# A change to a kernel

A Trainium2 kernel in raw Bass. Each change is traced through the code before it is run; then its result is given, and at the end why.

## The inputs

From the reference program:

~~~python
kernel_name = 'mk_gnn_ffn_d1_gnn_r32_635c2d'
~~~

The reference program's inputs, by name, type and shape:

~~~text
x: float32 [10000, 512]
src: int32 [5000]
dst: int32 [5000]
edge_type_2: int32 [5000]
L0_gnn_basis1: float32 [30, 512, 512]
L0_gnn_att1: float32 [2, 30]
L0_gnn_gate_w1: float32 [2, 512, 1]
L0_gnn_root1: float32 [512, 512]
L0_gnn_bias1: float32 [512]
L0_gnn_basis2: float32 [30, 512, 512]
L0_gnn_att2: float32 [2, 30]
L0_gnn_gate_w2: float32 [2, 512, 1]
L0_gnn_root2: float32 [512, 512]
L0_gnn_bias2: float32 [512]
L0_ffn_gate_w: float32 [8, 512]
L0_ffn_gate_b: float32 [8]
L0_ffn_sw1: float32 [2, 64, 512]
L0_ffn_sb1: float32 [2, 64]
L0_ffn_sw2: float32 [2, 512, 64]
L0_ffn_sb2: float32 [2, 512]
L0_ffn_rw1: float32 [8, 64, 512]
L0_ffn_rb1: float32 [8, 64]
L0_ffn_rw2: float32 [8, 512, 64]
L0_ffn_rb2: float32 [8, 512]
~~~

## The kernel

This version passes the check below. Parts that the changes do not touch are left out, as marked.

~~~python
import itertools
from contextlib import ExitStack
import concourse.bass as bass
from concourse import mybir
F32 = mybir.dt.float32
F32R = mybir.dt.float32r
I32 = mybir.dt.int32
I16 = mybir.dt.int16
BF16 = mybir.dt.bfloat16
ALU = mybir.AluOpType
ACT = mybir.ActivationFunctionType
AX_X = mybir.AxisListType.X
P = 128
EPS = 1e-5
class Pos:
    def __init__(self, k, i=None, step=0):
        self.k, self.i, self.step = k, i, step
    def __add__(self, n):
        return Pos(self.k + n, self.i, self.step)
    def times(self, a, b=0):
        c = a * self.k + b
        return c if self.i is None else self.i * (a * self.step) + c
# ... lines 23 to 25 left out
    def mod(self, n):
        assert self.step % n == 0
        return self.k % n
def wait(eng, sem, value):
    if not isinstance(value, int) or value > 0:
        eng.wait_ge(sem, value)
def gnn_moe_kernel(nc, x, src, dst, etype, basis, att, gate_w, root, bias,
                   moe_gate_wT, moe_gate_b, w1T, sb1, rb1, w2T, sb2, rb2, out):
    N, H = x.shape
    E = src.shape[0]
    KC = H // P
    QT = 4
    NB = basis[0].shape[0]
    R = att[0].shape[0]
    NE = rb1.shape[0]
    FH = w1T.shape[1]
    FC = FH // P
    NT = N // P + 1
    TAIL = N - P
    NG = NT // 2
    assert N % P and NT == 2 * NG + 1 and NT % 8 == 7
    PW = 2 * P
    NPAIR = (E + R * (PW - 1)) // PW
    ET = 2 * NPAIR
    assert NPAIR % 2 == 1
    ER, EC = 125, E // 125
    ISUB = 120 // NB
    BP = NB * ISUB
    BMAIN = BP // 16 * 16
    CS = P // 4
    EARLY = 28
    TURN_AT, REPEATS_AT, W_SPLIT_AT = 34, 42, [68, 64]
    ROOT2_AT, QUARTERS = 36, 4
    LEADS = {19: -4, 15: -3, 11: -2, 0: -1}
    TRASH = N
    NQ = N // (4 * P) + 1
    QLAST = 3
    LATE, LATE2 = 5, 11
    NA, NC = NT - LATE, NT - LATE2
# ... lines 65 to 67 left out
    SA, SB, SL, SC, SD, SE = "A", "B", "late A", "C", "D", "late C"
    FORMED = [0, 2]
    FW = 2 * P
    XW = H + 48
    STD, TOKEN, WHOLE, SHARES = H, H + 1, H + 8, H + 16
    CHAIN = [0, 1, 2, 3, 0, 2, 1, 3]
    UP_ORDER = [4, 5, 6, 7, 0, 1, 2, 3]
    KINDS = [(0, 2, 4), (3, 0, 3), (1, 2, 1), (1, 3, 6), (0, 1, 0), (2, 3, 2)]
    NKIND = 6
    HEAD = 3 * P
    KIND = FW + N
    XROWS = HEAD + NKIND * KIND
    NF = (N + NKIND * (FW - 1)) // FW
    FAR = 1.0e6
    LEAD_GROUPS = 5
    y1 = nc.dram_tensor("y1", (N + PW, H), F32, kind="Internal").ap()
    z = nc.dram_tensor("z", (N + PW, H), F32, kind="Internal").ap()
    records = nc.dram_tensor("records", (P * ET + P * EC, 2), I32, kind="Internal").ap()
    src_rows = nc.dram_tensor("src_rows", (ET, P), I16, kind="Internal").ap()
    sorted_rows = nc.dram_tensor("sorted_rows", (XROWS, XW), F32, kind="Internal").ap()
    w_dram = [nc.dram_tensor(f"w_dram{l}", (CS // 2, 4, 2 * R * ISUB, H), F32, kind="Internal").ap() for l in range(2)]
    ctx = ExitStack()
    with ctx:
# ... lines 91 to 100 left out
        def sb(name, shape, dt=F32):
            return place(name, shape, dt)[0]
# ... lines 103 to 105 left out
        before = sb("before", [P, P])
# ... lines 107 to 212 left out
        after = top[0]
# ... lines 214 to 269 left out
        bank = [ctx.enter_context(nc.psum_tensor(f"bank{i}", [P, 512], F32)) for i in range(8)]
        tpb, outb, wb, cnt = bank[0:2], bank[2:4], bank[4:6], bank[6]
        downb, turnb = wb, [*tpb, cnt]
        def sem(name):
            return ctx.enter_context(nc.semaphore(name))
# ... lines 275 to 283 left out
        s_chain = sem("vector_chain")
# ... lines 285 to 303 left out
        s_lo = sem("lo_written")
# ... lines 305 to 334 left out
        s_qag = sem("group_mean_and_variance")
        s_qrs = sem("group_rstd")
        s_stw = sem("expert_down_weights_loaded")
        s_stu = sem("expert_up_weights_loaded")
# ... lines 339 to 350 left out
        s_lgt = sem("logits_evacuated")
        s_lgx = sem("logits_by_token")
        s_l2 = sem("logits_shifted")
        s_ex = sem("exp_done")
        s_kind = sem("kinds_known")
        s_rank = sem("ranks_counted")
        s_qpos = sem("positions_of_group_known")
        s_pads = sem("rows_before_kinds_zeroed")
        s_token = sem("tokens_written")
# ... lines 360 to 379 left out
        s_ost = [sem(f"out_stored{i}") for i in range(4)]
        def wait_apart(eng, sem, value):
            wait(eng, sem, value)
            if not isinstance(value, int):
                eng.sem_inc(s_apart[0 if eng.engine == mybir.EngineType.DVE else 1], 1)
        def phase_of(S):
            for name, t0, t1 in ((SA, 0, NA), (SL, NA, NT), (SC, 0, NC), (SE, NC, NT)):
# ... lines 387 to 389 left out
        START = {SA: A0, SB: B0, SL: L0 - NA, SC: C0, SD: D0, SE: E0 - NC}
        NODES_BEFORE = {SA: 0, SL: 0, SC: NT, SE: NT}
        PAIRS_BEFORE = {SB: 0, SD: NPAIR}
        LAYER = {SA: 0, SB: 0, SL: 0, SC: 1, SD: 1, SE: 1}
        LAST = {SA: NA - 1, SC: NC - 1}
        STORES = [[(n // 2 + 1 - i) // 2 for i in range(2)] for n in (NA, NC)]
        def stored(i, layer):
            return 16 * sum(STORES[l][i] for l in range(layer + 1))
        def buffer_free(i, gg):
            return gg.div(2).times(16, 16 * (STORES[0][i] - (NG + 1) // 2) if gg.k > NG else 0)
# ... lines 400 to 407 left out
        class Pair:
            def __init__(self, phase, u):
# ... lines 410 to 415 left out
                self.own = 1 - u % 2
        def scattered(eng, layer):
            for j in range(2):
                eng.wait_ge(s_scat[j], 16 * NPAIR * (layer + 1))
        def pair_at(phase, u):
            return Pair(phase, u) if 0 <= u < NPAIR else None
# ... lines 422 to 426 left out
        def lead_in(st):
# ... lines 428 to 430 left out
            return None
        def walk(eng, phase, step):
            stop = CS
            for t in range(8):
                step(Step(phase, Pos(t)))
            with eng.Fori(1, stop // 8) as i:
                for k in range(8):
                    step(Step(phase, Pos(k, i, 8)))
# ... lines 439 to 441 left out
        LATE_DMAS = (LATE + 1) // 2
        def chunk_end(layer):
            return 2 * (CS - FORMED[layer])
# ... lines 445 to 456 left out
        late2_steps = [Step(SE, Pos(t)) for t in range(NC, NT)]
        LATE2_PAIRS = range(NC // 2, NG)
        def late2_buffer(g):
            k = (g - NC // 2) % 4
            return (yout[:, k % 2, :, :], k) if k < 2 else ((xn_a, late_out)[k - 2][:, :, :], k)
        def late2_added(eng):
            for k in range(5):
                eng.wait_ge(s_late2[k], 16 * (len(LATE2_PAIRS[k::4]) if k < 4 else 1))
        LAST_E = len(late2_steps) - 1
        LATE2_GROUP = NC * P // (QT * P)
        def is_tail(st):
            return st.t.i is None and st.t.k == NT - 1
        def tiles_of(q):
            return QLAST if q == NQ - 1 else QT
        def q_rows(table, q):
            if q == NQ - 1:
                return table[N - QLAST * P:N, :].rearrange("(p j) d -> p j d", j=QLAST)
            return table[0:QT * P * (NQ - 1), :].rearrange("(q p j) d -> q p j d", p=P, j=QT)[q]
        def group_of_pick(i):
            return min(NQ - 1, (i + 5) // 2)
        PICKS_FROM = [sum(group_of_pick(i) <= q for i in range(NF)) for q in range(NQ)]
        def exists(i):
            return i < NF
        def group_at(i, offset):
            q = (i + offset) // 2
            return q if (i + offset) % 2 == 0 and LEAD_GROUPS <= q < NQ else None
        def turned_in_slot(i):
            return group_at(i, 10)
        def routed_in_slot(i):
            return group_at(i, 9)
        def ranked_in_slot(i):
            q = (i + 8) // 2
            return q if i % 2 == 0 and q < NQ else None
        def picked_in_slot(i):
            if ranked_in_slot(i) is not None:
                return [t for t in (i + 3, i + 4) if t < NF]
            return [i + 4] if i > 2 * NQ - 10 and i + 4 < NF else []
        def rank_bank(q):
            return cnt if q < LEAD_GROUPS - 1 else bank[7]
        TURNS = [("a", 0), ("b", 0), ("x", 0)]
        for slot in range(NF):
            q = turned_in_slot(slot)
            TURNS += [(0, q), (1, q)] if q is not None else []
            TURNS += [("g", slot)]
            TURNS += [("a", slot + 1), ("b", slot + 1)] if slot + 1 < NF else []
            TURNS += [(2, q), (3, q)] if q is not None else []
            TURNS += [("x", slot + 1)] if slot + 1 < NF else []
        PLACE = {turn: n for n, turn in enumerate(TURNS)}
        def turn_bank(part, n):
            if (part, n) in PLACE:
                return turnb[PLACE[part, n] % 3]
            return outb[part % 2]
        def wait_turn_bank(eng, part, n):
            if (part, n) not in PLACE:
                wait(eng, s_qtf, KC * n + part - 1)
                return
            place_ = PLACE[part, n]
            if place_ < 3:
                eng.wait_ge(s_lo, 2 * (NT + ET))
                return
            part, n = TURNS[place_ - 3]
            if part == "g":
                eng.wait_ge(s_grl, n + 1)
            elif part == "x":
                eng.wait_ge(s_cwt, n + 1)
            elif part in ("a", "b"):
                eng.wait_ge(s_flo, 2 * n + (1 if part == "a" else 2))
            else:
                eng.wait_ge(s_qtf, KC * n + part + 1)
        def routed_bank(j):
            return outb[0][:, j * FW:(j + 1) * FW]
        shared_bank = outb[1][:, 0:FW]
        def out_bank(st):
            return (wb if st.phase == SE else outb)[st.T.mod(2)]
        block = ctx.enter_context(nc.Block())
        @block.sync
        def _(sp):
            def load_pair(phase, g):
                gg = g + (NG + 1) * LAYER[phase]
                tiles = 1 if g.i is None and g.k == NG else 2
                table = x if phase == SA else y1
                sp.dma_start(xin[:, gg.mod(4), 0:tiles, :], pair_rows(table, g, tiles)).then_inc(s_xin[gg.mod(4)], 16)
            def load_basis(layer, c):
                cg, u = c + CS * layer, c.div(2)
                rows = basis[layer].rearrange("b (s i) o -> (b s) i o", s=ISUB)\
                    .rearrange("p (u j c) o -> c p u j o", j=4, c=2)[c.mod(2)]
                for q in (slice(0, BMAIN), slice(BMAIN, BP)):
                    if u.i is None:
                        source = rows[q, u.k]
                    else:
                        source = rows[q, bass.ds(u.times(1), 1)].rearrange("p u j o -> p (u j) o")
                    sp.dma_start(basis_t[q, cg.mod(2), :, :], source).then_inc(s_bin[cg.mod(2)], 16)
            def store_w(layer, u):
                ug = u + CS // 2 * layer
                wait(sp, s_wv, ug.times(1, 1))
                for j in range(4):
                    if u.i is None:
                        dst_rows = w_dram[layer][u.k, j]
                    else:
                        dst_rows = w_dram[layer][bass.ds(u.times(1), 1), j].rearrange("u m o -> (u m) o")
                    sp.dma_start(dst_rows, wevac[32 * j:32 * j + 2 * R * ISUB, ug.mod(2), :]).then_inc(s_wst[ug.mod(2)], 16)
            def step(st):
                if st.phase == SC and st.t.i is None and st.t.k == 0:
                    scattered(sp, 0)
                    for g in range(4):
                        sp.wait_ge(s_norm, min(NT, 2 * (NG - 3 + g) + 2))
                        load_pair(SC, Pos(g))
# ... lines 564 to 715 left out
        def _(pool):
# ... lines 717 to 886 left out
            scattered(pool, 1)
            def add_late2(g):
                rows, k = late2_buffer(g)
                pool.wait_ge(s_y, NT + 2 * g + 2)
                pool.dma_start(pair_rows(z, Pos(g), 2), rows, accum_op=ALU.add).then_inc(s_late2[k], 16)
            def group_rstd(q):
                s, n = q % 2, tiles_of(q)
                v, r, m = qvar[:, s, 0:n], qrstd[:, s, 0:n], qnmr[:, s, 0:n]
                pool.wait_ge(s_qag, QT * q + n)
                wait(pool, s_qn, QT * (q - 1))
                pool.tensor_scalar(v, qmv[:, s, 0:n, 1], EPS, None, ALU.add).then_inc(s_qrs, 1)
                pool.wait_ge(s_qrs, 3 * q + 1)
                pool.tensor_tensor(r, v, minus_half[:, 0:n], ALU.pow).then_inc(s_qrs, 1)
                pool.wait_ge(s_qrs, 3 * q + 2)
                pool.tensor_tensor(m, qmv[:, s, 0:n, 0], r, ALU.mult).then_inc(s_qrs, 1)
                pool.wait_ge(s_qrs, 3 * q + 3)
                pool.tensor_scalar(m, m, -1.0, None, ALU.mult).then_inc(s_qst, 1)
            def group_extras(q):
                s, n = q % 2, tiles_of(q)
                high, low = (stage[q % 4][:, 0:n, SHARES + 3 * NR2 - 2 + k] for k in range(2))
                mean = qmv[:, s, 0:n, 0]
                if q < 4:
                    pool.wait_ge(s_qs, 1)
                pool.tensor_tensor(stage[q % 4][:, 0:n, STD], qvar[:, s, 0:n], qrstd[:, s, 0:n], ALU.mult).then_inc(s_qx, 1)
                pool.tensor_copy(high.bitcast(F32R), mean).then_inc(s_qx, 1)
                pool.wait_ge(s_qx, 3 * q + 2)
                pool.tensor_tensor(low, mean, high, ALU.subtract).then_inc(s_qx, 1)
            def add_z(q):
                if q == LATE2_GROUP:
                    late2_added(pool)
                pool.wait_ge(s_zin[q % 4], 16 * (q // 4 + 1))
                pool.dma_start(stage[q % 4][:, 0:tiles_of(q), 0:H], q_rows(z, q),
                               accum_op=ALU.add).then_inc(s_zadd[q % 4], 16)
            def sort_rows(q):
                s, n = q % 2, tiles_of(q)
                pool.wait_ge(s_qpos, q + 1)
                tokens = stage[q % 4][:, 0:n, TOKEN]
                if q == NQ - 1:
                    pool.tensor_copy(tokens, token_last[:]).then_inc(s_token, 1)
                else:
                    pool.tensor_scalar(tokens, token_base[:], float(QT * P * q), None, ALU.add).then_inc(s_token, 1)
                pool.wait_ge(s_token, q + 1)
                pool.wait_ge(s_qx, 3 * q + 3)
                for j in range(n):
                    pool.indirect_dma_start(out=sorted_rows, in_=stage[q % 4][:, j, :], in_offset=None,
                                            out_offset=bass.IndirectOffsetOnAxis(ap=pos[:, q % 4, j:j + 1], axis=0))\
                        .then_inc(s_sorted[q % 4], 16)
            def rows_of_tile(i):
                pool.wait_ge(s_pick, i + 1)
                pool.wait_ge(s_xt[i % 4], 16 * (i // 4 + 1))
                pool.tensor_tensor(hidden_part[:], pick[:, i, 4:5], pick[:, i, 0:1], ALU.subtract).then_inc(s_rows, 1)
                pool.wait_ge(s_rows, 4 * i + 1)
                pool.tensor_scalar(far_row[:], row_index[:], hidden_part[:, 0:1], FAR, ALU.is_lt,
                                   ALU.mult).then_inc(s_rows, 1)
                pool.wait_ge(s_rows, 4 * i + 2)
                pool.tensor_tensor(far_row[:], xt[i % 4][:, :, TOKEN], far_row[:], ALU.add).then_inc(s_rows, 1)
                pool.wait_ge(s_rows, 4 * i + 3)
                pool.tensor_copy(out_row[:, i % 4, :], far_row[:]).then_inc(s_rows, 1)
            def store_tile(i):
                pool.wait_ge(s_rows, 4 * i + 4)
                for j in range(2):
                    pool.wait_ge(s_oe, 2 * i + j + 1)
                    pool.indirect_dma_start(out=out, in_=xt[i % 4][:, j, 0:H], in_offset=None,
                                            out_offset=bass.IndirectOffsetOnAxis(ap=out_row[:, i % 4, j:j + 1], axis=0),
                                            bounds_check=N - 1, oob_is_err=False).then_inc(s_ost[i % 4], 16)
            for q in range(4):
                add_z(q)
            add_late2(LATE2_PAIRS[0])
            add_late2(LATE2_PAIRS[1])
            group_rstd(0)
            group_extras(0)
            add_late2(LATE2_PAIRS[2])
            add_late2(LATE2_PAIRS[3])
            group_rstd(1)
            group_extras(1)
            add_late2(LATE2_PAIRS[4])
            group_rstd(2)
            group_extras(2)
            pool.wait_ge(s_y, 2 * NT)
            pool.dma_start(z[TAIL + again:N, :], scratch[again:P, :], accum_op=ALU.add).then_inc(s_late2[-1], 16)
            sort_rows(0)
            group_rstd(3)
            group_extras(3)
            sort_rows(1)
            add_z(4)
            sort_rows(2)
            add_z(5)
            group_rstd(4)
            group_extras(4)
            sort_rows(3)
            add_z(6)
            rows_of_tile(0)
            group_rstd(5)
            for i in range(NF):
                q = ranked_in_slot(i)
                if q is not None and q > 4:
                    group_extras(q)
                if i:
                    store_tile(i - 1)
                if exists(i + 1):
                    rows_of_tile(i + 1)
                if group_at(i, 14) is not None and group_at(i, 14) > 6:
                    add_z(group_at(i, 14))
                if q is not None:
                    sort_rows(q)
                if group_at(i, 11) is not None and group_at(i, 11) > 5:
                    group_rstd(group_at(i, 11))
            store_tile(NF - 1)
        @block.scalar
        def _(act):
            act.wait_ge(s_root[0], 16)
            act.activation(root1h[:], stage0[:], ACT.Copy).then_inc(s_rooth, 1)
            def norm(st):
                par, j = st.gg.mod(4), st.t.mod(2)
                wait(act, s_stat, st.gg.times(1, 1))
                if st.phase == SL and st.t.k < NA + 2:
                    wait(act, s_tp, st.t.k - 1)
                else:
                    wait(act, s_tp, st.T.times(1, -1))
                act.activation(xn_a[:, st.t.mod(2), :], xin[:, par, j, :], ACT.Identity,
                               bias=nmr[:, par, j:j + 1], scale=rstd[:, par, j:j + 1]).then_inc(s_norm, 1)
            def hi(st):
                wait(act, s_tp, st.T.times(1, 1))
                wait(act, s_mm, st.T.times(1, -1))
                s = st.T.mod(2)
                f = ACT.Relu if st.layer else ACT.Copy
                act.activation(th_a[:, s, :], tpb[s][:], f).then_inc(s_hi, 1)
            def edge_hi(pr):
                for b in range(2):
                    wait(act, s_tp, pr.T + b + 1)
                    wait(act, s_mm, pr.T - 2)
                    act.activation(th[pr.own][:, b, :], tpb[(pr.T + b) % 2][:], ACT.Copy).then_inc(s_hi, 1)
            def edge_xn(pr):
                for e in (pr.e, pr.e + 1):
                    s = e % 4
                    wait(act, s_el, e - 3)
                    if pr.phase == SB:
                        wait(act, s_est, pr.U + 1)
# ... lines 1025 to 1055 left out
            def expert_hi(n):
                act.wait_ge(*((s_stw, 16) if n < FC else (s_stu, 32)))
                m = slice(512 * n, 512 * n + 512)
                if n < FC:
                    o, i = (t[:].rearrange("p k f -> p (k f)")[:, m] for t in (w2h, stage_w2))
                elif n == FC:
                    o, i = w1sh[:], stage_w1s[:]
                else:
                    slot = UP_ORDER[n - FC - 1]
                    o, i = w1qh[:, :, slot, :], stage_w1q[:, :, CHAIN[slot], :]
                act.activation(o, i, ACT.Copy).then_inc(s_ewh, 1)
# ... lines 1067 to 1119 left out
            for u in range(NPAIR):
                pair_step(SD, u)
            def q_norm(q):
                s = q % 2
                act.wait_ge(s_qst, q + 1)
                for j in range(tiles_of(q)):
                    rows = stage[q % 4][:, j, 0:H]
                    act.activation(rows, rows, ACT.Identity, bias=qnmr[:, s, j:j + 1],
                                   scale=qrstd[:, s, j:j + 1]).then_inc(s_qn, 1)
            def q_full(q, k):
                n = tiles_of(q) * P
                act.wait_ge(s_qtp, KC * q + k + 1)
                if k == 0:
                    wait(act, s_lg, q)
                act.activation(tfull[:, k, 0:n], turn_bank(k, q)[:, 0:n], ACT.Copy).then_inc(s_qtf, 1)
            def q_logits(q):
                n = tiles_of(q) * P
                act.wait_ge(s_lg, q + 1)
                wait(act, s_lgx, q)
                act.activation(lgt[:, 0:n], bank[7][:, 0:n], ACT.Identity, bias=gbias[:, 0:1]).then_inc(s_lgt, 1)
            def q_exp(q):
                n = tiles_of(q)
                act.wait_ge(s_l2, q + 1)
                act.activation(ex[:, :, 0:n, :], lg2[:, :, 0:n, :], ACT.Exp).then_inc(s_ex, 1)
            def f_hi(i, part):
                h = 0 if part == "a" else 1
                act.wait_ge(s_turn, 3 * i + h + 1)
                wait(act, s_ups, i - 1)
                act.activation(tth[:, i % 2, 2 * h:2 * h + 2, :].rearrange("p k t -> p (k t)"), turn_bank(part, i)[:],
                               ACT.Copy).then_inc(s_fhi, 1)
            def f_shares(i):
                act.wait_ge(s_turn, 3 * i + 3)
                wait(act, s_dn, 2 * (i - 1))
                act.activation(cwt[:, i % 2, :], turn_bank("x", i)[:, 0:FW], ACT.Copy).then_inc(s_cwt, 1)
            def gelu_routed(i):
                act.wait_ge(s_upr, i + 1)
                wait(act, s_gturn, i)
                act.activation(gelr[:].rearrange("p j f -> p (j f)"), outb[0][:], ACT.Gelu).then_inc(s_ger, 1)
            def gelu_shared(i):
                act.wait_ge(s_ups, i + 1)
                wait(act, s_gl, i)
                act.activation(gels[:], shared_bank, ACT.Gelu, bias=b1[:, 0:1]).then_inc(s_ges, 1)
            def shared_hi(i):
                act.wait_ge(s_ges, i + 1)
                wait(act, s_dn, 2 * i)
                act.activation(gsh[:], gels[:], ACT.Copy).then_inc(s_gh, 1)
            def routed_hi(i):
                act.wait_ge(s_gturn, i + 1)
                wait(act, s_dn, 2 * i)
                act.activation(grh[:].rearrange("p c t -> p (c t)"), turn_bank("g", i)[:], ACT.Copy).then_inc(s_grh, 1)
            for i in range(len(late2_steps)):
                if i + 1 < len(late2_steps):
                    hi(late2_steps[i + 1])
                if i == 0:
                    message(Pair(SD, NPAIR - 1), 1)
                if i < FC:
                    expert_hi(i)
                if i >= 2:
                    expert_hi(FC + i - 2)
                if i == 9:
                    q_norm(0)
            for k in range(KC):
                q_full(0, k)
            q_norm(1)
            q_logits(0)
            for k in range(KC):
                q_full(1, k)
            q_exp(0)
            q_norm(2)
            for q in range(1, 4):
                q_logits(q)
                if q < 3:
                    for k in range(KC):
                        q_full(q + 1, k)
                q_exp(q)
                if q == 1:
                    q_norm(3)
            q_norm(4)
            for part in ("a", "b"):
                f_hi(0, part)
            f_shares(0)
            for k in range(KC):
                q_full(4, k)
            q_logits(4)
            q_exp(4)
            q_norm(5)
            for i in range(NF):
                q_turn, q_route = turned_in_slot(i), routed_in_slot(i)
                gelu_routed(i)
                if q_turn is not None:
                    q_full(q_turn, 0)
                    q_full(q_turn, 1)
                if q_route is not None:
                    q_logits(q_route)
                gelu_shared(i)
                shared_hi(i)
                routed_hi(i)
                if exists(i + 1):
                    f_hi(i + 1, "a")
                    f_hi(i + 1, "b")
                if q_turn is not None:
                    q_full(q_turn, 2)
                    q_full(q_turn, 3)
                if exists(i + 1):
                    f_shares(i + 1)
                if q_route is not None:
                    q_exp(q_route)
                q = group_at(i, 11)
                if q is not None and q > 5:
                    q_norm(q)
        @block.tensor
        def _(pe):
            def product(out_ap, hi_t, lo_t, hi_m, lo_m, ks, start=True, stop=True):
                ks = list(ks)
                for k in ks:
                    for a, b in ((hi_t, hi_m), (lo_t, hi_m), (hi_t, lo_m)):
                        first = start and k == ks[0] and a is hi_t and b is hi_m
                        last = stop and k == ks[-1] and b is lo_m
                        ins = pe.matmul(out_ap, a(k), b(k), start=first, stop=last)
                return ins
            pe.wait_ge(s_const, 1)
            pe.wait_ge(s_cnt, 1)
            pe.matmul(cnt[0:ER, 0:1], before[0:ER, 0:ER], e_scan[:, EC - 1:EC], start=True, stop=True)
            pe.matmul(cnt[:, 1:2], ones[0:ER, :], e_scan[:, EC - 1:EC], start=True, stop=True).then_inc(s_cnt, 1)
# ... lines 1244 to 1340 left out
            def q_transpose(q, k):
                n = tiles_of(q)
                if k == 0:
                    pe.wait_ge(s_qn, QT * q + n)
                wait_turn_bank(pe, k, q)
                for j in range(n):
                    ins = pe.transpose(turn_bank(k, q)[:, j * P:(j + 1) * P], stage[q % 4][:, j, k * P:(k + 1) * P], ident[:])
                ins.then_inc(s_qtp, 1)
            def logits(q):
                pe.wait_ge(s_qtf, KC * q + KC)
                wait(pe, s_l2, q)
                if q >= LEAD_GROUPS:
                    pe.wait_ge(s_qpos, q)
                n = tiles_of(q) * P
                for k in range(KC):
                    ins = pe.matmul(bank[7][32 * k:32 * k + 32, 0:n], gwp[:, k, :], tfull[:, k, 0:n],
                                    start=True, stop=True, tile_position=(0, 32 * k))
                ins.then_inc(s_lg, 1)
            def logits_by_token(q):
                pe.wait_ge(s_lgt, q + 1)
                for j in range(tiles_of(q)):
                    ins = pe.transpose(bank[7][:, j * P:(j + 1) * P], lgt[:, j * P:(j + 1) * P], ident[:])
                ins.then_inc(s_lgx, 1)
            def count_ranks(q):
                pe.wait_ge(s_kind, q + 1)
                wait(pe, s_qpos, q)
                o = rank_bank(q)[:, 0:QT * NKIND]
                pe.matmul(o, before16[:], is_kind[:, 3:3 + QT, :].rearrange("p j b -> p (j b)"), start=True, stop=False)
                for k in range(3):
                    pe.matmul(o, ones16[:], is_kind[:, k:k + QT, :].rearrange("p j b -> p (j b)"), start=False, stop=k == 2)
                for j in range(QT):
                    ins = pe.matmul(rank_bank(q)[:, QT * NKIND:(QT + 1) * NKIND], ones16[:], is_kind[:, 3 + j, :],
                                    start=j == 0, stop=j == QT - 1)
                ins.then_inc(s_rank, 1)
# ... lines 1375 to 1389 left out
            def up_routed(i, j, slot):
                cols = slice(j * P, (j + 1) * P)
                if j == 0:
                    pe.wait_ge(s_flo, 2 * i + 2)
                    pe.wait_ge(s_cwt, i + 1)
                    if i:
                        pe.wait_ge(s_ger, i)
                    else:
                        pe.wait_ge(s_qtf, KC * LEAD_GROUPS)
                def w(t):
                    return lambda k: t[:, k, bass.ds(slot, 2), :].rearrange("p c f -> p (c f)")
                product(routed_bank(j), lambda k: tth[:, i % 2, k, cols], lambda k: ttl[:, i % 2, k, cols], w(w1qh), w(w1ql),
                        range(KC), stop=False)
                return pe.matmul(routed_bank(j), cwt[:, i % 2, cols], b1r[:, bass.ds(slot, 2), :].rearrange("p c f -> p (c f)"),
                                 start=False, stop=True)
            def up_shared(i):
                wait(pe, s_ges, i)
                product(shared_bank, lambda k: w1sh[:, k, :], lambda k: w1sl[:, k, :],
                        lambda k: tth[:, i % 2, k, :], lambda k: ttl[:, i % 2, k, :], range(KC)).then_inc(s_ups, 1)
            def turn_hidden(i):
                pe.wait_ge(s_gs, 2 * i + 2)
                wait_turn_bank(pe, "g", i)
                b = turn_bank("g", i)
                for c, j in itertools.product(range(2), range(2)):
                    ins = pe.transpose(b[:, c * FW + j * P:c * FW + (j + 1) * P], gelr[:, j, c * P:(c + 1) * P], ident[:])
                ins.then_inc(s_gturn, 1)
            def down_first(i, j):
                if i:
                    pe.wait_ge(s_oe, 2 * (i - 1) + j + 1)
                elif j == 0:
                    pe.wait_ge(s_y, 2 * NT)
                cols = slice(j * P, (j + 1) * P)
                pe.matmul(downb[j][:], cwt[:, i % 2, cols], b2r[:], start=True, stop=False)
                pe.wait_ge(s_gl, i + 1)
                product(downb[j][:], lambda k: gsh[:, cols], lambda k: gsl[:, cols], lambda k: w2h[:, k, :], lambda k: w2l[:, k, :],
                        [0], start=False, stop=False)
            def down_routed(i, j, chunks):
                pe.wait_ge(s_grl, i + 1)
                cols = slice(j * P, (j + 1) * P)
                def w(t):
                    return lambda k: t[:, bass.ds(chunks[k], 1), :].rearrange("p c d -> p (c d)")
                product(downb[j][:], lambda k: grh[:, k, cols], lambda k: grl[:, k, cols], w(w2h), w(w2l), range(2),
                        start=False).then_inc(s_dn, 1)
            def late2_step(e):
                st = late2_steps[e]
                if not is_tail(st):
                    transpose(Step(SE, st.t + 1))
                multiply(st)
            def turn_group(q):
                for k in range(KC):
                    q_transpose(q, k)
            for e in range(LAST_E):
                late2_step(e)
            pe.wait_ge(s_msg, 2 * ET)
            turn_group(0)
            late2_step(LAST_E)
            pe.wait_ge(s_qs, 1)
            logits(0)
            turn_group(1)
            logits_by_token(0)
            logits(1)
            turn_group(2)
            count_ranks(0)
            logits_by_token(1)
            logits(2)
            turn_group(3)
            count_ranks(1)
            logits_by_token(2)
            logits(3)
            count_ranks(2)
            logits_by_token(3)
            for part in ("a", "b", "x"):
                turn_tile(0, part)
            turn_group(4)
            count_ranks(3)
            logits(4)
            logits_by_token(4)
            pe.wait_ge(s_ewl, FC + 1 + len(CHAIN))
            def picked(i):
                pe.wait_ge(s_pick, i + 1)
                tops = (len(CHAIN) - 2, FC - 1, FC - 1)
                return [pe.value_load(pick_int[0:1, i, c:c + 1], min_val=int(c > 1), max_val=tops[c - 1]) for c in (1, 2, 3)]
            chosen = picked(0)
            for i in range(NF):
                q_turn, q_route, q_rank = turned_in_slot(i), routed_in_slot(i), ranked_in_slot(i)
                slot, chunks = chosen[0], chosen[1:]
                for j in range(2):
                    ins = up_routed(i, j, slot)
                ins.then_inc(s_upr, 1)
                if q_rank is not None:
                    count_ranks(q_rank)
                if q_turn is not None:
                    q_transpose(q_turn, 0)
                    q_transpose(q_turn, 1)
                if q_route is not None:
                    logits(q_route)
                up_shared(i)
                turn_hidden(i)
                if exists(i + 1):
                    turn_tile(i + 1, "a")
                    turn_tile(i + 1, "b")
                if q_route is not None:
                    logits_by_token(q_route)
                for j in range(2):
                    down_first(i, j)
                if q_turn is not None:
                    q_transpose(q_turn, 2)
                    q_transpose(q_turn, 3)
                down_routed(i, 0, chunks)
                if exists(i + 1):
                    turn_tile(i + 1, "x")
                    chosen = picked(i + 1)
                down_routed(i, 1, chunks)
        @block.vector
        def _(dve):
            chained = [0]
            def link(ins):
                chained[0] += 1
                ins.then_inc(s_chain, 1)
                dve.wait_ge(s_chain, chained[0])
            def count_relation():
                dve.wait_ge(s_edges, 48)
# ... lines 1512 to 1572 left out
            def y_out(st):
                wait(dve, s_mm, st.T.times(1, 1))
                apart = is_tail(st)
                if st.phase == SE and st.g.k - 4 in LATE2_PAIRS and not apart:
                    dve.wait_ge(s_late2[0], 16)
                elif st.t.mod(2) == 0 and not apart and (st.phase != SE or late2_buffer(st.g.k)[1] < 2):
# ... lines 1579 to 1634 left out
            def expert_lo(n):
                dve.wait_ge(s_ewh, n + 1)
                m = slice(512 * n, 512 * n + 512)
                if n < FC:
                    o, i, h = (t[:].rearrange("p k f -> p (k f)")[:, m] for t in (w2l, stage_w2, w2h))
                elif n == FC:
                    o, i, h = w1sl[:], stage_w1s[:], w1sh[:]
                else:
                    slot = UP_ORDER[n - FC - 1]
                    o, i, h = w1ql[:, :, slot, :], stage_w1q[:, :, CHAIN[slot], :], w1qh[:, :, slot, :]
                dve.tensor_tensor(o, i, h.bitcast(F32), ALU.subtract).then_inc(s_ewl, 1)
# ... lines 1646 to 1734 left out
            for u in range(NPAIR):
                pair_step(SD, u)
            def bias_rows():
                dve.wait_ge(s_sm2, 16 * (3 + 2 + 5))
                first = b1r[:, 0:4, :].rearrange("p c f -> p (c f)")
                link(dve.tensor_copy(first, b2lo[:]))
                for k in range(2):
                    link(dve.tensor_tensor(b2lo[:], b2lo[:], first.bitcast(F32), ALU.subtract))
                link(dve.scalar_tensor_tensor(out=first, in0=b2lo[:], scalar=lo_row[:, 0:1], in1=first.bitcast(F32),
                                              op0=ALU.mult, op1=ALU.add))
                halves = b1r[:, 0:4, :].rearrange("p (a c) f -> p c a f", c=2)
                for k in range(2):
                    dve.tensor_copy(b1r[:, 4 + 2 * k:6 + 2 * k, :], halves[:, k, :, :].bitcast(F32))
                link(dve.tensor_copy(b2r[:], b2[:]))
                link(dve.tensor_tensor(b2lo[:], b2[:], b2r[:].bitcast(F32), ALU.subtract))
                link(dve.tensor_tensor(b2lo[:], b2lo[:], b2r[:].bitcast(F32), ALU.subtract))
                link(dve.scalar_tensor_tensor(out=b2r[:], in0=b2lo[:], scalar=lo_row[:, 0:1], in1=b2r[:].bitcast(F32),
                                              op0=ALU.mult, op1=ALU.add))
            def router_tiles():
                scattered(dve, 1)
                dve.wait_ge(s_sm2, 16 * (3 + 2 + 5))
                dve.tensor_copy(before16[:], before[:])
                dve.tensor_copy(ones16[:], ones[:])
                dve.memset(is_kind[:], 0.0)
                dve.memset(topv[:], 3.0e38)
                dve.memset(gwp[:, :, NE:32], 0.0)
                for t in stage:
                    dve.memset(t[:, :, H:SHARES], 0.0)
                for t in stage:
                    ins = dve.memset(t[:, :, SHARES:XW], 0.0)
                link(ins)
                dve.tensor_copy(gwp[:, :, 0:NE], gw[:])
                for t, k in itertools.product(stage, range(2)):
                    ins = dve.memset(t[:, :, SHARES + k * NR2 + NE:SHARES + (k + 1) * NR2], 1.0)
                ins.then_inc(s_qs, 1)
            def q_stats(q, js):
                s, n = q % 2, tiles_of(q)
                for j in js:
                    if j >= n:
                        continue
                    if j == 0:
                        dve.wait_ge(s_zadd[q % 4], 16 * (q // 4 + 1))
                    dve.bn_stats(qbn[:, s, j, :], stage[q % 4][:, j, 0:H]).then_inc(s_qbn, 1)
                if js[-1] == QT - 1:
                    dve.wait_ge(s_qbn, QT * q + n)
                    wait(dve, s_qx, 3 * (q - 1))
                    for j in range(n):
                        dve.bn_aggr(qmv[:, s, j, :], qbn[:, s, j, :]).then_inc(s_qag, 1)
            def route_a(q):
                n = tiles_of(q)
                dve.wait_ge(s_lgx, q + 1)
                parts = bank[7][:, 0:n * P].rearrange("p (j k e) -> p j e k", k=KC, e=32)[:, :, 0:NE, :]
                link(dve.tensor_reduce(lg[:, 0, 0:n, :], parts, AX_X, ALU.add))
                for j in range(n):
                    ins = dve.max(mx8[:, j, :], lg[:, 0, j, :])
                link(ins)
                link(dve.tensor_copy(topv[:, 0:n, 0:2], mx8[:, 0:n, 0:2]))
                for j in range(n):
                    ins = dve.match_replace(lg[:, 1, j, :], topv[:, j, :], lg[:, 0, j, :], -1.0e30)
                link(ins)
                wait(dve, s_ex, q)
                highest = mx8[:, 0:n, 0:1].rearrange("p (a j) e -> p a j e", a=1).to_broadcast([P, 2, n, NE])
                dve.tensor_tensor(lg2[:, :, 0:n, :], lg[:, :, 0:n, :], highest, ALU.subtract).then_inc(s_l2, 1)
            def route_b(q):
                n = tiles_of(q)
                dve.wait_ge(s_ex, q + 1)
                dve.tensor_tensor(kept[:, 0:n, :], ex[:, 0, 0:n, :], ex[:, 1, 0:n, :], ALU.subtract)
                link(dve.tensor_reduce(sm[:, 0:n], ex[:, 0, 0:n, :], AX_X, ALU.add))
                link(dve.reciprocal(rc[:, 0:n], sm[:, 0:n]))
                shares = stage[q % 4][:, 0:n, :]
                whole, low = shares[:, :, WHOLE:WHOLE + NE], shares[:, :, SHARES + 2 * NR2:SHARES + 2 * NR2 + NE]
                high = shares[:, :, SHARES:SHARES + 2 * NR2].rearrange("p j (k e) -> p j k e", k=2)[:, :, :, 0:NE]
                link(dve.tensor_tensor(whole, kept[:, 0:n, :],
                                       rc[:, 0:n].rearrange("p (j a) -> p j a", a=1).to_broadcast([P, n, NE]), ALU.mult))
                link(dve.tensor_copy(high.bitcast(F32R), whole.rearrange("p j (k e) -> p j k e", k=1).to_broadcast([P, n, 2, NE])))
                dve.tensor_tensor(low, whole, high[:, :, 0, :], ALU.subtract)
            def sort_kinds(q):
                n = tiles_of(q)
                wait(dve, s_rank, q)
                whole = stage[q % 4][:, 0:n, WHOLE:WHOLE + NE]
                kind = is_kind[:, 3:3 + n, :]
                if n < QT:
                    link(dve.memset(is_kind[:, 3 + n:3 + QT, :], 0.0))
                link(dve.tensor_reduce(held[:, 0:n, :], whole.rearrange("p j (c t) -> p j c t", t=2), AX_X, ALU.add))
                left = held[:, 0:n, 0:2].rearrange("p j (a b) -> p j a b", b=1).to_broadcast([P, n, 2, 2])
                right = held[:, 0:n, 2:4].rearrange("p j (a b) -> p j a b", a=1).to_broadcast([P, n, 2, 2])
                dve.tensor_tensor(kind[:, :, 0:4].rearrange("p j (a b) -> p j a b", a=2), left, right, ALU.logical_and)
                link(dve.tensor_reduce(half[:, 0:n, :], held[:, 0:n, :].rearrange("p j (h t) -> p j h t", t=2), AX_X, ALU.add))
                ins = link(dve.tensor_scalar(kind[:, :, 4], half[:, 0:n, 1], 0.0, None, ALU.is_equal))
                ins = dve.scalar_tensor_tensor(out=kind[:, :, 5], in0=half[:, 0:n, 0], scalar=0.0, in1=kind[:, :, 4],
                                               op0=ALU.is_equal, op1=ALU.is_gt)
                if q == NQ - 1:
                    link(ins)
                    ins = dve.tensor_tensor(kind, kind, valid[:].rearrange("p (j a) -> p j a", a=1).to_broadcast([P, n, NKIND]),
                                            ALU.mult)
                ins.then_inc(s_kind, 1)
            def positions(q):
                s, n = q % 2, tiles_of(q)
                dve.wait_ge(s_rank, q + 1)
                wait(dve, s_sorted[q % 4], 16 * QT * (q // 4))
                before_q = lim[:, (q + 1) % 2, :, :] if q else lim_base[:]
                o = rank_bank(q)[:, 0:n * NKIND].rearrange("p (j b) -> p j b", b=NKIND)
                counted = rank_bank(q)[:, QT * NKIND:(QT + 1) * NKIND].rearrange("p (a b) -> p a b", a=1)
                first = before_q[:, 0:1, :].to_broadcast([P, n, NKIND])
                dve.tensor_tensor(lim[:, s, :, :], counted.to_broadcast([P, 2, NKIND]), before_q, ALU.add)
                link(dve.tensor_tensor(rank[:, 0:n, :], o, first, ALU.add))
                link(dve.tensor_tensor(rank[:, 0:n, :], rank[:, 0:n, :], is_kind[:, 3:3 + n, :], ALU.mult))
                link(dve.tensor_reduce(posf[:, 0:n], rank[:, 0:n, :], AX_X, ALU.add))
                if q == NQ - 1:
                    link(dve.scalar_tensor_tensor(out=again_row[:], in0=valid[:], scalar=0.5, in1=again_row[:],
                                                  op0=ALU.is_lt, op1=ALU.mult))
                    link(dve.tensor_tensor(posf[:, 0:n], posf[:, 0:n], again_row[:], ALU.add))
                dve.tensor_scalar(pos[:, q % 4, 0:n], posf[:, 0:n], float(FW), None, ALU.add).then_inc(s_qpos, 1)
            def pick_tile(i):
                q = group_of_pick(i)
                dve.wait_ge(s_qpos, q + 1)
                limit, far, last = lim[:, q % 2, 0, :], lim[:, q % 2, 1, :], kinds[:, 4, :]
                dve.tensor_tensor(kinds[:, 0, :], limit, last, ALU.min)
                link(dve.tensor_tensor(pick_key[:], far, last, ALU.subtract))
                link(dve.tensor_reduce(pick_top[:], pick_key[:], AX_X, ALU.max))
                keys = pick_key[:].rearrange("p (a b) -> p a b", a=1).to_broadcast([P, 6, NKIND])
                link(dve.scalar_tensor_tensor(out=pick_all[:], in0=keys, scalar=pick_top[:, 0:1], in1=kinds[:],
                                              op0=ALU.is_equal, op1=ALU.mult))
                link(dve.tensor_reduce(pick[:, i, :], pick_all[:], AX_X, ALU.add))
                dve.tensor_copy(pick_int[0:1, i, :], pick[0:1, i, 0:4])
                link(dve.tensor_tensor(last, last, pick_all[:, 5, :], ALU.add))
                dve.sem_inc(s_pick, 1)
            def f_lo(i, part):
                h = 0 if part == "a" else 1
                dve.wait_ge(s_fhi, 2 * i + h + 1)
                to = [t[:, i % 2, 2 * h:2 * h + 2, :].rearrange("p k t -> p (k t)") for t in (ttl, tth)]
                dve.tensor_tensor(to[0], turn_bank(part, i)[:], to[1].bitcast(F32), ALU.subtract).then_inc(s_flo, 1)
            def weigh(i, c, chunk):
                dve.wait_ge(s_ger, i + 1)
                part = gelr[:, :, c * P:(c + 1) * P].rearrange("p j (e f) -> p j e f", e=2)
                share = xt[i % 4][:, :, bass.ds(2 * chunk + (WHOLE - 2), 2)].rearrange("p j (e a) -> p j e a", a=1)
                dve.tensor_tensor(part, part, share.to_broadcast([P, 2, 2, P // 2]), ALU.mult).then_inc(s_gs, 1)
            def shared_lo(i):
                dve.wait_ge(s_gh, i + 1)
                dve.tensor_tensor(gsl[:], gels[:], gsh[:].bitcast(F32), ALU.subtract).then_inc(s_gl, 1)
            def routed_lo(i):
                dve.wait_ge(s_grh, i + 1)
                to = [t[:].rearrange("p c t -> p (c t)") for t in (grl, grh)]
                dve.tensor_tensor(to[0], turn_bank("g", i)[:], to[1].bitcast(F32), ALU.subtract).then_inc(s_grl, 1)
            def f_out(i, j):
                dve.wait_ge(s_dn, 2 * i + j + 1)
                t = xt[i % 4]
                dve.scalar_tensor_tensor(out=t[:, j, 0:H], in0=t[:, j, 0:H], scalar=t[:, j, STD:STD + 1], in1=downb[j][:],
                                         op0=ALU.mult, op1=ALU.add).then_inc(s_oe, 1)
            lo(late2_steps[0])
            for e, st in enumerate(late2_steps):
                if not is_tail(st):
                    lo(Step(SE, st.t + 1))
                y_out(st)
                if e < FC:
                    expert_lo(e)
                if e >= 2:
                    expert_lo(FC + e - 2)
                if e == 6:
                    router_tiles()
                if e == 7:
                    q_stats(0, range(QT))
                if e == 9:
                    q_stats(1, range(QT))
            route_a(0)
            q_stats(2, range(QT))
            route_b(0)
            sort_kinds(0)
            route_a(1)
            positions(0)
            q_stats(3, range(QT))
            route_b(1)
            sort_kinds(1)
            route_a(2)
            positions(1)
            bias_rows()
            route_b(2)
            sort_kinds(2)
            route_a(3)
            positions(2)
            pick_tile(0)
            q_stats(4, range(QT))
            route_b(3)
            sort_kinds(3)
            for part in ("a", "b"):
                f_lo(0, part)
            positions(3)
            pick_tile(1)
            pick_tile(2)
            route_a(4)
            q_stats(5, range(QT))
            route_b(4)
            sort_kinds(4)
            for i in range(NF):
                q_route, q_rank, q_first, q_more = routed_in_slot(i), ranked_in_slot(i), group_at(i, 12), group_at(i, 11)
                if i:
                    for j in range(2):
                        f_out(i - 1, j)
                if q_more is not None and q_more > 5:
                    q_stats(q_more, range(2, QT))
                chunks = [dve.value_load(pick_int[0:1, i, c:c + 1], min_val=1, max_val=FC - 1) for c in (2, 3)]
                for c in range(2):
                    weigh(i, c, chunks[c])
                if q_rank is not None:
                    positions(q_rank)
                shared_lo(i)
                routed_lo(i)
                if exists(i + 1):
                    f_lo(i + 1, "a")
                    f_lo(i + 1, "b")
                if q_route is not None:
                    route_a(q_route)
                for t in picked_in_slot(i):
                    pick_tile(t)
                if q_first is not None and q_first > 5:
                    q_stats(q_first, range(2))
                if q_route is not None:
                    route_b(q_route)
                    sort_kinds(q_route)
            for j in range(2):
                f_out(NF - 1, j)
def kernel(**inputs):
    import numpy as _np
    import concourse.bacc as _bacc
    from concourse import mybir as _mybir
    from concourse.bass_utils import run_bass_kernel_spmd as _run
    nc = _bacc.Bacc("TRN2", target_bir_lowering=False, num_devices=1)
    f = {k.replace("L0_", ""): _np.asarray(v) for k, v in inputs.items()}
    laid = {k: f[k] for k in ("x", "src", "dst", "edge_type_2", "gnn_basis1", "gnn_basis2", "gnn_att1", "gnn_att2",
                              "gnn_gate_w1", "gnn_gate_w2", "gnn_root1", "gnn_root2", "gnn_bias1", "gnn_bias2",
                              "ffn_gate_b", "ffn_sb1", "ffn_rb1", "ffn_sb2", "ffn_rb2")}
    d = f["x"].shape[1]
    laid["gate_wT"] = f["ffn_gate_w"].T
    laid["w1T"] = _np.concatenate([f["ffn_sw1"].reshape(-1, d), f["ffn_rw1"].reshape(-1, d)]).T
    laid["w2T"] = _np.concatenate([f["ffn_sw2"].transpose(0, 2, 1).reshape(-1, d),
                                   f["ffn_rw2"].transpose(0, 2, 1).reshape(-1, d)])
    arrays, ap = {}, {}
    for name, a in laid.items():
        a = _np.ascontiguousarray(a)
        arrays["in_" + name] = a
        ap[name] = nc.dram_tensor("in_" + name, a.shape, _mybir.dt.from_np(a.dtype), kind="ExternalInput").ap()
    out = nc.dram_tensor("out", f["x"].shape, _mybir.dt.from_np(f["x"].dtype), kind="ExternalOutput").ap()
# ... lines 1977 to 1984 left out
~~~

## The check

Each version is built for the chip and then run in the instruction-level simulator with its race detector on. The run must end, and the outputs must be finite and agree with the reference within bounds. A version can fail by a data race, a semaphore race, a deadlock, NaN or inf, wrong values, a read of memory that it has not written, or a refusal by the build. The simulator fills memory that was never written with NaN and refuses most reads of bytes that still belong to an earlier tile. The race detector takes semaphore waits and drains, with what follows from them, as order. Queue order serves between TensorE's matmuls and transposes, except in the row-tile case below; on another engine it does not order a compute instruction's write after an earlier compute instruction's read, whatever the distance. It also counts as data races, when nothing orders them, two engines on one PSUM bank and 32-partition quadrant, reads included; two matmuls from different row tiles of one tiling mode into one bank and quadrant; and two Pool instructions in which different Q7 cores both read or both write the same 16 partitions, the cores being counted from each operand's start partition. A wait on an engine's compute instruction covers its earlier compute instructions. Most reads of SBUF or PSUM bytes last written under another tensor's name are refused, padding included.

## Change 1, to the kernel above

~~~diff
--- before.py
+++ after.py
@@ -959,22 +959,19 @@
             add_late2(LATE2_PAIRS[3])
             group_rstd(1)
             group_extras(1)
-            add_late2(LATE2_PAIRS[4])
             group_rstd(2)
             group_extras(2)
+            add_late2(LATE2_PAIRS[4])
+            group_rstd(3)
+            group_extras(3)
             pool.wait_ge(s_y, 2 * NT)
             pool.dma_start(z[TAIL + again:N, :], scratch[again:P, :], accum_op=ALU.add).then_inc(s_late2[-1], 16)
-            sort_rows(0)
-            group_rstd(3)
-            group_extras(3)
-            sort_rows(1)
-            add_z(4)
-            sort_rows(2)
-            add_z(5)
+            for q in range(4):
+                sort_rows(q)
+                if q:
+                    add_z(q + 3)
             group_rstd(4)
             group_extras(4)
-            sort_rows(3)
-            add_z(6)
             rows_of_tile(0)
             group_rstd(5)
             for i in range(NF):
@@ -1176,24 +1173,18 @@
                     expert_hi(i)
                 if i >= 2:
                     expert_hi(FC + i - 2)
-                if i == 9:
+                if i == LAST_E - 2:
                     q_norm(0)
-            for k in range(KC):
-                q_full(0, k)
-            q_norm(1)
+                    for k in range(KC):
+                        q_full(0, k)
             q_logits(0)
-            for k in range(KC):
-                q_full(1, k)
-            q_exp(0)
-            q_norm(2)
             for q in range(1, 4):
+                q_norm(q)
+                q_exp(q - 1)
+                for k in range(KC):
+                    q_full(q, k)
                 q_logits(q)
-                if q < 3:
-                    for k in range(KC):
-                        q_full(q + 1, k)
-                q_exp(q)
-                if q == 1:
-                    q_norm(3)
+            q_exp(3)
             q_norm(4)
             for part in ("a", "b"):
                 f_hi(0, part)
@@ -1438,30 +1429,24 @@
             def turn_group(q):
                 for k in range(KC):
                     q_transpose(q, k)
-            for e in range(LAST_E):
+            for e in range(LAST_E - 1):
                 late2_step(e)
             pe.wait_ge(s_msg, 2 * ET)
             turn_group(0)
-            late2_step(LAST_E)
+            late2_step(LAST_E - 1)
             pe.wait_ge(s_qs, 1)
             logits(0)
-            turn_group(1)
             logits_by_token(0)
-            logits(1)
-            turn_group(2)
-            count_ranks(0)
-            logits_by_token(1)
-            logits(2)
-            turn_group(3)
-            count_ranks(1)
-            logits_by_token(2)
-            logits(3)
-            count_ranks(2)
-            logits_by_token(3)
+            late2_step(LAST_E)
+            for q in range(1, 4):
+                turn_group(q)
+                logits(q)
+                logits_by_token(q)
+                count_ranks(q - 1)
+            count_ranks(3)
             for part in ("a", "b", "x"):
                 turn_tile(0, part)
             turn_group(4)
-            count_ranks(3)
             logits(4)
             logits_by_token(4)
             pe.wait_ge(s_ewl, FC + 1 + len(CHAIN))
@@ -1890,37 +1875,37 @@
                     expert_lo(e)
                 if e >= 2:
                     expert_lo(FC + e - 2)
+                if e == 5:
+                    router_tiles()
                 if e == 6:
-                    router_tiles()
-                if e == 7:
                     q_stats(0, range(QT))
-                if e == 9:
+                if e == 8:
                     q_stats(1, range(QT))
+            q_stats(2, range(QT))
             route_a(0)
-            q_stats(2, range(QT))
             route_b(0)
             sort_kinds(0)
+            q_stats(3, range(QT))
             route_a(1)
             positions(0)
-            q_stats(3, range(QT))
             route_b(1)
             sort_kinds(1)
             route_a(2)
             positions(1)
-            bias_rows()
             route_b(2)
             sort_kinds(2)
             route_a(3)
             positions(2)
             pick_tile(0)
-            q_stats(4, range(QT))
             route_b(3)
             sort_kinds(3)
-            for part in ("a", "b"):
-                f_lo(0, part)
+            bias_rows()
             positions(3)
             pick_tile(1)
             pick_tile(2)
+            q_stats(4, range(QT))
+            for part in ("a", "b"):
+                f_lo(0, part)
             route_a(4)
             q_stats(5, range(QT))
             route_b(4)
~~~

### Trace

1. The hunks in order.
- Pool prologue: `add_late2(LATE2_PAIRS[4])` moves behind group 2. `group_rstd(3)`/`group_extras(3)` move ahead of the scratch add. `sort_rows(0..3)` alternate with `add_z(4..6)`, all before `group_rstd(4)`. Touches qvar, qrstd, qnmr, stage, s_qst, s_qx, s_zadd.
- Scalar: `q_norm(0)` and `q_full(0, k)` enter loop trip `LAST_E - 2`. Groups 1 to 3 become norm, exp of the previous group, full, logits. Touches tfull, lgt, ex, outb.
- Tensor: `turn_group(0)`, `logits(0)` and `logits_by_token(0)` interleave with the last two late steps. Groups 1 to 3 become a loop. `count_ranks(3)` moves ahead of `turn_tile(0, ...)`. Touches outb, bank[7], cnt, tpb.
- Vector: `router_tiles` and `q_stats(0)`, `q_stats(1)` come one trip earlier. `q_stats(2)`, `q_stats(3)`, `q_stats(4)`, `bias_rows` and `f_lo(0)` move.

2. Size of the late phase: NC = NT - 11, so there are 11 steps and LAST_E = 10. NC is even, and LATE2_PAIRS holds 5 pairs. Pair m needs `s_y >= NT + 2g + 2`, that is late steps 0..2m+1.

3. Pool prologue: can it stall for ever? `group_rstd(0)` needs s_qag 4, from `q_stats(0)` at e = 6. The adds before it need only steps 0..3. `group_rstd(1)` needs `q_stats(1)` at e = 8, and pair 3 before it needs step 7. `group_rstd(2)` needs s_qag 12 and s_qn 4. Its `q_stats(2)` follows trip e = 10. That trip's y_out is the tail, and its step-8 predecessor waits `s_late2[0], 16`, issued long before. Pair 4 is not needed by it in the printed lines (the rest of y_out is left out). No cycle here.

4. Scalar trip i = 8: `hi(9)`, expert_hi, `q_norm(0)`, four q_full. The Tensor queue runs late steps 0..8, then turn_group(0). Step 8 does transpose(9) and multiply(8). Its lo(8) comes in Vector trip 7, whose `expert_lo(FC + 5)` waits s_ewh FC + 6. With FC = 5 that is 11, and the Scalar counts after trips 0..7 are 1, 2, 4, 6, 8, 9, 10, 11, so it is met. The sum is FC + i - 1 after any trip i >= FC - 1. Then late step 9 transposes step 10, which hi(10) in trip 9 needs. Closed.

5. `logits_by_token(0)` waits s_lgt 1. Scalar reaches q_logits(0) after trips 9 and 10; hi(10) needs transpose(10), already issued, and trip 10 has no hi. Late step 10 then needs lo(10) from Vector trip 9, which needs hi(10). Vector trip 10 then gets its multiply. No cycle.

6. Loop q = 1: turn_group(1) needs s_qn 8, from `q_norm(1)`, after group_rstd(1). q_exp(0) waits s_l2 1, from route_a(0), which waits s_lgx 1. `q_full(1,0)` waits s_lg 1, so tfull is free. logits(1) waits s_qtf 8 and s_l2 1, so bank[7] has been read by Vector. count_ranks(0) waits s_kind 1, set before route_a(1). Trip 2 has the same shape: count_ranks(1) needs s_kind 2 and s_qpos 1, both ahead of route_a(2)'s end. Trip 3: count_ranks(2) follows logits_by_token(3), and positions(2) follows route_a(3). Closed.

7. Reuse of qbn without a link between q_stats calls: bn_stats(2) writes slot 0 after bn_aggr(0) read it. The `dve.wait_ge(s_qbn, 8)` inside q_stats(1) waits for a later Vector instruction, which covers bn_aggr(0). bn_stats(3) is covered in the same way by the wait for 12. qmv is guarded by `wait(dve, s_qx, 3 * (q - 1))`.

8. qvar slot 1 for group 3: the earlier reader is group_extras(1). Its `pool.wait_ge(s_qx, 5)` covers that read. qrstd and qnmr are guarded by `wait(pool, s_qn, 8)`.

9. The moved `count_ranks(3)`: which bank? `rank_bank(q)` gives cnt for q < LEAD_GROUPS - 1 = 4, so group 3 counts into cnt, columns 0..29. Its reader is `positions(3)` on Vector, which waits s_rank 4 and reads `rank_bank(q)` in two tensor_tensor instructions.

10. Who writes cnt next? TURNS starts ("a",0), ("b",0), ("x",0), so PLACE["x",0] = 2, and `turnb[2]` with `turnb = [*tpb, cnt]` is cnt. f_shares(0) reads `turn_bank("x", 0)[:, 0:FW]`, columns 0..255 of cnt, so turn_tile(0, "x") fills them, overlapping the ranks. In the new order the Tensor queue has count_ranks(3), turn_tile(0,"a"), ("b"), ("x").

11. Does a wait hold "x" until positions(3) has read? wait_turn_bank for place_ < 3 waits only `s_lo, 2 * (NT + ET)`, met in the late phase. The body of turn_tile is left out, but its waits can be bounded. In the version before the change, turn_tile(0,"x") preceded count_ranks(3) on the Tensor queue, and positions(3) needs that count. That version ends, so no wait of turn_tile(0) could then depend on positions(3).

12. Could the new order make such a wait imply it? The tile needs pick 0, `group_of_pick(0)` = 2, and rows sorted from groups 0..2. pick_tile(0) stands before sort_kinds(3) and positions(3) on Vector. sort_rows(2) waits s_qpos 3, met by positions(2), and precedes sort_rows(3) on Pool. Neither brings positions(3) with it. The moved `f_lo(0)` and `q_stats(4)` do come after positions(3), yet places 0..2 wait for no s_flo, and f_hi(0) waits on the turn, not the reverse.

13. Timing: Vector has sort_kinds(3), then the whole of bias_rows(), then positions(3). Tensor needs only s_kind 4 and s_qpos 3 to pass count_ranks(3), then goes to the tile turn. The first later Tensor wait tied to positions(3) is in turn_group(4), through group_rstd(4) behind sort_rows(3), and count_ranks(4)'s `wait(pe, s_qpos, 4)`. Both come after "x". In the former order turn_group(4) k = 2 waited for q_full(4,1), which follows f_shares(0), before cnt was reused for ranks; the opposite order has no such guard. This is a Tensor write and a Vector read of one bank and its quadrants with nothing between them. The Trainium skill's PSUM page says that such a pair must be semaphore-guarded by bank and quadrant.

14. The remainder: positions(3) needs count_ranks(3), now earlier. sort_rows(3) and add_z(6) then proceed, group_rstd(4) follows q_stats(4), and q_norm(4) releases f_hi(0) and turn_group(4). The printed lines show no cycle; the order of loads on the sync queue is left out. add_z at LATE2_GROUP keeps late2_added after all the late adds whenever that group is 4 or more.

15. Weighing: no deadlock was found, and operands and spaces are unchanged. The unguarded overwrite of cnt by turn_tile(0,"x") against positions(3) is absent from every chain on any schedule. Overwritten counts could also yield wrong positions, but the race detector should report the missing order first. The forecast is a data race on cnt.

Verdict before the run: it fails with a data race (chance of passing: 5 in 100).

### Result

The version failed with a data race.

~~~text
PsumBankConflict: PSUM bank conflict (core 0): PE WRITE(bank6) and the earlier DVE READ(bank6) both use PSUM bank 6, partitions 0-31, and nothing orders them: the earlier instruction is DVE instruction #1227 and engine PE is only synchronized with DVE instructions through #1215.
Prior Instruction I-26011 : DVE TensorTensor out=[dt.float32@rank_192_set:[[24, 128], [1, 24]]] in=[dt.float32@bank6_set:[[512, 128], [1, 24]], dt.float32@lim_150_set:[[24, 128], [0, 4], [1, 6]]] op=AluOpType.add  update:S[vector_chain]++1
Current Instruction I-14901 :  PE Matmult wait:S[lo_written]>=242 out=[dt.float32@bank6_set:[[512, 128], [1, 128]]] in=[dt.float32@ident_49_set:[[128, 128], [1, 128]], dt.float32@xt0_165_set+432:[[1120, 128], [1, 128]]] start_tensor_calc=True stop_tensor_calc=True is_transpose=True tile_size=(128, 128) tile_position=(0, 0) 
~~~

## Trying a fix

Step 13 found it: I-26011 is the rank add of `positions(3)`, DVE #1227; I-14901 is the `turn_tile(0, "x")` transpose into bank6, `cnt`. Its `lo_written` wait reaches only #1215. The moved `count_ranks(3)` needs `s_qpos` 4 behind it, before "x".

~~~diff
--- before.py
+++ after.py
@@ -1446,4 +1446,6 @@
             count_ranks(3)
             for part in ("a", "b", "x"):
+                if part == "x":
+                    pe.wait_ge(s_qpos, LEAD_GROUPS - 1)
                 turn_tile(0, part)
             turn_group(4)
~~~

`LEAD_GROUPS - 1` is 4, and the fourth `s_qpos` comes from the last instruction of `positions(3)`, after both its reads of `cnt`. That call needs `count_ranks(3)`, already queued, and no output of tile 0, so the wait closes no cycle. Later groups count into `bank[7]`, which `logits` guards with `s_qpos`. What remains is a second fault in the moved group 4 work or in left-out placements and loads; the printed waits there appear complete. Chance of passing: 87 in 100.

The patched version passed the check.

The pass confirms that `pe.wait_ge(s_qpos, LEAD_GROUPS - 1)` cures the fault by real order; the patched version was not run on a chip. "Its `lo_written` wait reaches only #1215" is false: that wait concerns the late phase, and #1215 is most likely the `s_kind` increment that `count_ranks(3)` waits for. The "x" turn gives up its overlap with `bias_rows()` and `positions(3)`. Moving only `count_ranks(3)` back behind `turn_group(4)` would not do: `turn_group(4)` waits for `q_norm(4)` and so for `group_rstd(4)`, which now stands behind `sort_rows(3)`. That call waits for `positions(3)`, which needs `count_ranks(3)`, so the queues would deadlock.

## Why change 1 failed

Two engines on one PSUM bank and quadrant need a semaphore between them; the rule is that of the PSUM page. Formerly `turn_tile(0, ...)` came before `count_ranks(3)`, and `turn_group(4)` held that count back until tile 0's shares had been evacuated. A run on a chip could go wrong: the transpose can replace unread counts, and simultaneous access raises `PSUM_COLLISION` with wrong reads.

The trace in hindsight. The forecast was right. Steps 9 to 13 decided it.

Step 13 is false in a side remark: "turn_group(4) k = 2 waited for q_full(4,1)". With KC = 4 the wait is `KC * n + part - 1` = 17, met by `q_full(4, 0)`; `q_full(4, 1)` is what k = 3 waits for. Both follow `f_shares(0)`, so the protection described in the former order stands.

Steps 11 and 12 worked around the left-out body of `turn_tile`; the failing run settles that doubt. Step 3 rested on a partly left-out `y_out`. The failure does not settle that, though the patched version's pass shows no deadlock there in the simulator.

To carry over. When a reorder swaps two Tensor writers of one shared PSUM bank, find the reader of the writer now first and check that the second writer waits for it; a wait that served the old order may guard only the other reader.
